# A change to a kernel

A Trainium2 kernel in raw Bass. Each change is traced through the code before it is run; then its result is given, and at the end why.

## The inputs

The reference program's inputs, by name, type and shape:

~~~text
L0_attn_x: float32 [16, 512, 256]
L0_attn_Wqkv: float32 [256, 768]
L0_attn_Wout: float32 [256, 256]
L0_ffn_Wr: float32 [8, 256]
L0_ffn_br: float32 [8]
L0_ffn_Wl1: float32 [8, 256, 1024]
L0_ffn_bl1: float32 [8, 1024]
L0_ffn_Wl2: float32 [8, 512, 256]
L0_ffn_bl2: float32 [8, 256]
L0_ffn_biases_N: float32 [8]
L1_attn_Wq: float32 [256, 256]
L1_attn_bq: float32 [256]
L1_attn_Wk: float32 [256, 256]
L1_attn_bk: float32 [256]
L1_attn_Wv: float32 [256, 256]
L1_attn_bv: float32 [256]
L1_attn_Wo: float32 [256, 256]
L1_attn_bo: float32 [256]
L1_ffn_weight: float32 [256, 256]
~~~

## The kernel

This version passes the check below. Parts that the changes do not touch are left out, as marked.

~~~python
import numpy as np
import concourse.bass as bass
from concourse import mybir
from contextlib import ExitStack
F32 = mybir.dt.float32
F32R = mybir.dt.float32r
BF16 = mybir.dt.bfloat16
I32 = mybir.dt.int32
ALU = mybir.AluOpType
ACT = mybir.ActivationFunctionType
AX = mybir.AxisListType
B, T, D = 16, 512, 256
P = 128
NT = T // P
KC = D // P
H, DH = 16, 16
HG = 4
NG = H // HG
NE, FF = 8, 512
EPS = 1e-5
WINDOW = 128
MASKED = -1e30
STORED = (((0, 3), (0, 2), (0, 1)), ((0, 1), (0, 1), (0, 1), (1, 1), (1, 1), (2, 1)))
STORED_AT = ((0, 3, 5), (0, 1, 2, 3, 4, 5))
NR = 6
VW = DH + 1
RING = 4
ROWS = NR * DH
AUG = ROWS + 2
class Seq:
    def __init__(self, pair, c):
        self.pair, self.c = pair, c
    def __add__(self, n):
        return Seq(self.pair, self.c + n)
    @property
    def slot(self):
        return self.c % 2
    def index(self):
        return self.c if self.pair is None else self.pair * 2 + self.c
    def count(self, per_seq, n=0):
        rest = self.c * per_seq + n
        return max(rest, 0) if self.pair is None else self.pair * (2 * per_seq) + rest
    def slot_count(self, per_use):
        rest = (self.c // 2 + 1) * per_use
        return max(rest, 0) if self.pair is None else self.pair * per_use + rest
def fresh(engine):
    engine.get_value_cache().nocache = True
def bank_steps(first, width):
    out = []
    for b in range(NT):
        w = width(b)
        per = 512 // w
        out += [(b, h, per, first(b), w) for h in range(0, HG, per)]
    return out
def merged(lists):
    out = []
    for items in lists:
        out += items
    return [step for _, _, step in sorted((pos, n, step) for n, (pos, step) in enumerate(out))]
def counted(order, kinds):
    return {st: n for n, st in enumerate(st for st in order if st[0] in kinds)}
held = {}
def attention(nc, name, *args):
    held["attention"] = (name,) + args
def pipeline(nc, name, x_in, x_out, w_all, w_out, tables, biases, window, scale, consts, routed, mixed, ternary_w):
    ident_d, identb_d, masks_d = consts
    if window:
        s_steps = bank_steps(lambda b: max(0, b - 1) * P, lambda b: min(2, b + 1) * P)
        t_steps = bank_steps(lambda b: b * P, lambda b: min(2, NT - b) * P)
    else:
        s_steps = bank_steps(lambda b: 0, lambda b: (b + 1) * P)
        t_steps = bank_steps(lambda b: b * P, lambda b: (NT - b) * P)
    NSG = len(s_steps)
    NS = NSG * NG
    p_width = [w for b, h, per, q0, w in t_steps if h == 0]
    NTAB = tables.shape[0]
    parts_d = nc.dram_tensor(f"{name}_parts_dram", [2, 2, NR, 2, P, T], BF16, kind="Internal").ap()
    def main_steps(i):
        units = [(g, b) for g in range(NG) for b in range(NT)]
        t_of = {b: [k for k, st in enumerate(t_steps) if st[0] == b] for b in range(NT)}
        def scores(u):
            return [(t_steps[k][2] * t_steps[k][4] + 256, ("T", i, u[0], k)) for k in t_of[u[1]]]
        timed = scores(units[0])
        for n, u in enumerate(units):
            nxt = scores(units[n + 1]) if n + 1 < len(units) else []
            timed += nxt[:1] + [(4 * p_width[u[1]], ("PV", i) + u)] + nxt[1:]
        total, at, out = sum(c for c, _ in timed), 0, []
        for c, st in timed:
            out.append(((at + c / 2) / total, st))
            at += c
        return out
    def turn(i):
        s, m, o = i + 1, i + 2, i - 1
        out = []
        if 0 <= i < B:
            out += [(0.05, ("minus", i, 1, 0)), (0.19, ("minus", i, 1, 1))]
            main = main_steps(i)
            out += main
            done = {st[2]: pos for pos, st in main if st[0] == "PV" and st[3] == NT - 1}
            for g in range(NG):
                out.append((done[g] + 0.001, ("sums", i, g)))
                if g < NG - 1:
                    out += [(done[g] + 0.035, ("flip", i, g)), (done[g] + 0.055, ("scale", i, g))]
        if 0 <= o < B:
            out += [(0.02, ("flip", o, NG - 1)), (0.04, ("scale", o, NG - 1)), (0.08, ("back", o, 0)),
                    (0.105, ("back", o, 1)), (0.13, ("out", o, 0)), (0.15, ("out", o, 1)), (0.155, ("add", o, 0)),
                    (0.175, ("add", o, 1))]
            out += [(0.185 + 0.015 * t, ("stats2", o, t)) for t in range(NT)] + [(0.235, ("aggr2", o))]
            if routed:
                out += [(0.28 + 0.02 * t, ("norm2", o, t)) for t in range(NT)]
                out += [(0.18, ("y", o)), (0.54, ("turn2", o, 0)), (0.56, ("turn2", o, 1)), (0.64, ("score", o)),
                        (0.736, ("exp2", o)), (0.842, ("place", o))]
                out += [(0.70 + 0.0142 * k, ("gates", o, k)) for k in range(20)]
            else:
                out += [(0.255 + 0.015 * t, ("norm2", o, t)) for t in range(NT)]
                out += [(0.33, ("turn2", o, 0)), (0.345, ("turn2", o, 1)), (0.39, ("last", o, 0)), (0.405, ("last", o, 1)),
                        (0.42, ("final", o, 0)), (0.435, ("final", o, 1)), (0.44, ("y", o))]
        if routed and 0 <= i - 2 < B:
            out += [(0.20 + 0.055 * k, ("scatter", i - 2, k)) for k in range(2 * NT)]
        if routed:
            for j, at in ((2 * i, 0.14), (2 * i + 1, 0.40)):
                if 0 <= j < NE * NW // WCOLS:
                    out += [(at, ("fetch", j)), (at + 0.16, ("high", j)), (at + 0.17, ("rest", j)), (at + 0.20, ("keep", j))]
            if i == B:
                out.append((0.03, ("pads",)))
        if 0 <= s < B:
            lo, hi = 0.03, 0.97
            out += [(lo + (hi - lo) * (k + 0.5) / NS, ("S", s, k // NSG, k % NSG)) for k in range(NS)]
            out += [(0.01, ("v", s)), (0.035, ("vcopy", s, 0)), (0.055, ("vcopy", s, 1)), (0.575 if mixed else 0.505, ("minus", s, 0, 0)), (0.68, ("minus", s, 0, 1))]
        for n, back in ((m, 1), (m + 1, 0)):
            if not 0 <= n < B or n == m and m and not mixed:
                continue
            if mixed:
                steps = [(0.455, ("load", n)), (1.07, ("aggr", n))]
                for t in range(NT):
                    steps += [(0.60 + 0.02 * t, ("gather", n, 0, t)), (0.76 + 0.03 * t, ("mix", n, 0, t)),
                              (0.78 + 0.03 * t, ("gather", n, 1, t)), (0.91 + 0.025 * t, ("mix", n, 1, t)),
                              (1.0 + 0.015 * t, ("stats", n, t))]
            else:
                steps = [(0.55, ("load", n)), (0.88, ("aggr", n))] + [(0.80 + 0.02 * t, ("stats", n, t)) for t in range(NT)]
            out += [(at - back, st) for at, st in steps if n == 0 and back or n and int(at) == back]
        if biases and 0 <= m < B:
            out.append((0.70, ("shift", m)))
        if biases and m == 0:
            out.append((0.22, ("bias",)))
        if mixed and s == 0:
            out.append((0.0, ("quantise",)))
        if 0 <= m < B:
            out += [(0.12 + 0.015 * t if mixed else 0.125 + 0.015 * t, ("norm", m, t)) for t in range(NT)]
            out += [(0.205, ("turn", m, 0)), (0.22, ("turn", m, 1))]
            for a in range(2):
                p = 0.265 + 0.18 * a if mixed else 0.27 + 0.13 * a
                out += [(p, ("project", m, a)), (p + 0.04, ("rope", m, a, 0)), (p + 0.065, ("rope", m, a, 1)),
                        (p + 0.15, ("part", m, a, 0)), (p + 0.21, ("part", m, a, 1)), (p + 0.27, ("store", m, a))]
            out += [(0.72 + 0.04 * g, ("stack", m, g)) for g in range(NG - 1)] + [(1.0, ("stack", m, NG - 1))]
        return out
    order = []
    for i in range(-2, B + 2):
        order += merged([turn(i)])
    bank_use = counted([st for st in order if not (st[0] in ("turn", "out", "turn2", "last") and st[2])],
                       ("v", "turn", "project", "out", "turn2", "score", "last"))
    flip_use = counted([st for st in order if st[0] != "minus" or st[3]], ("flip", "back", "minus"))
    exps_before = {st: sum(other[0] == "T" for other in order[:n]) for n, st in enumerate(order) if st[0] == "scatter"}
    ctx = ExitStack()
    with ctx:
        def sb(n, shape, dt=F32):
            return ctx.enter_context(nc.sbuf_tensor(f"{name}_{n}", shape, dt))
        semaphores = []
        def give_back():
            nc.clear_and_free_semaphores(semaphores)
            nc.all_engine_barrier()
        ctx.callback(give_back)
        def sem(n):
            semaphores.append(nc.alloc_semaphore(name=f"{name}_{n}"))
            return semaphores[-1]
        bank = [ctx.enter_context(nc.psum_tensor(f"{name}_bank{i}", [P, 512], F32)) for i in range(8)]
        WB, SB_, TB_, PVB, TRB = bank[0:2], bank[2:4], bank[4:6], bank[6], bank[7]
        wh = sb("wh", [P, KC, 3 * D], F32R)
        wl = sb("wl", [P, KC, 3 * D], F32R)
        wo = sb("wo", [P, KC, D])
        tab = sb("tab", [P, NTAB, T])
        ident = sb("ident", [P, P])
        identb = sb("identb", [P, P], BF16)
        mask = sb("mask", [P, 2, 512], BF16)
        smask = sb("smask", [P, 512], BF16)
        junk = sb("junk", [P, 2, 512], BF16)
        if biases:
            bqk = sb("bqk", [P, 4])
            boa = sb("boa", [P, D])
        power = sb("power", [P, NT])
        xt = [sb(f"xt{i}", [P, NT, D]) for i in range(RING)]
        xn = sb("xn", [P, NT, D])
        stats, stats2 = (sb(f"stats{i}", [P, NT, 6]) for i in range(2))
        mv, mv2 = (sb(f"mv{i}", [P, NT, 2]) for i in range(2))
        ve, ve2 = (sb(f"ve{i}", [P, NT]) for i in range(2))
        rstd, rstd2 = (sb(f"rstd{i}", [P, NT]) for i in range(2))
        lean, lean2 = (sb(f"lean{i}", [P, NT]) for i in range(2))
        shift, shift2 = (sb(f"shift{i}", [P, NT]) for i in range(2))
        xh = sb("xh", [P, KC, T], F32R)
        xl = sb("xl", [P, KC, T], F32R)
        rt = sb("rt", [P, 4, T])
        qk = sb("qk", [P, 2, 2, T])
        parts = sb("parts", [P, 2, 3, 2, T], BF16)
        qst = [sb(f"qst{i}", [AUG, H, T], BF16) for i in range(2)]
        kst = [sb(f"kst{i}", [AUG, H, T], BF16) for i in range(2)]
        va = [sb(f"va{i}", [P, NT, H * VW + 32 - VW]) for i in range(2)]
        nmax = sb("nmax", [P, NT, H])
        nparts = [sb(f"nparts{i}", [P, NT, 2, H // 2], BF16) for i in range(2)]
        nmt = [sb(f"nmt{i}", [H, T], BF16) for i in range(2)]
        pr = [sb(f"pr{b}", [P, HG, p_width[b]]) for b in range(NT)]
        ou = sb("ou", [P, T])
        rec = [sb(f"rec{i}", [P, NT, HG]) for i in range(2)]
        on = sb("on", [P, NT, D])
        ot = sb("ot", [P, KC, T])
        bvc = ot[:, 0, 0:KC * P].rearrange("p (c n) -> p c n", c=KC)
        bob = ot[:, 1, 0:D]
        all_ones = ot[:, 1, D:D + P]
        if routed:
            xs, wr_d, br_d, bn_d, below_d, before_d, choice, ws_d, w1_d, w2_d, starts_d, kept = routed
            gate, place, expert, taken = choice
            rn, row, tile_tab, per_expert, yrow, scattered, padded = kept
            ws = sb("ws", [P, 2, WCOLS])
            starts = sb("starts", [P, NE + NE * NE + TILES + NJ])
            base = sb("base", [P, 2, B * NT])
            below = sb("below", [P, NE, NE])
            before = sb("before", [P, P], BF16)
            ones = sb("ones", [P, P], BF16)
            numbers = sb("numbers", [P, NE])
            wr = sb("wr", [P, KC, NE])
            brb = sb("brb", [P, NE])
            bnb = sb("bnb", [P, NE])
            sc = sb("sc", [P, NT, NE])
            bs = sb("bs", [P, NT, NE])
            ex = sb("ex", [P, NT, NE])
            gt = sb("gt", [P, NT, NE, NE])
            ge = sb("ge", [P, NT, NE, NE])
            rank = sb("rank", [P, NT, NE])
            red = sb("red", [P, 4, NT])
            hot = sb("hot", [P, 2, NT, NE])
            picked = sb("picked", [P, 3, 2, NT, NE])
            weight = sb("weight", [P, 2, NT])
            spot = sb("spot", [P, 2, NT])
            who = sb("who", [P, 2, NT])
            chosen = sb("chosen", [P, NT, NE], BF16)
            pos = sb("pos", [P, NT, NE])
        if mixed:
            ys, gate_d, yrow_d = mixed
            gate = sb("gate", [P, 2, B * NT])
            yrow = sb("yrow", [P, 2, B * NT], I32)
            yg = sb("yg", [P, NT, D])
            tern = sb("tern", [P, KC, D])
            factor = sb("factor", [P, 1])
        const_loaded, ident_loaded, index_loaded, w_loaded, ones_loaded = (
            sem(n) for n in ("const_loaded", "ident_loaded", "index_loaded", "w_loaded", "ones_loaded"))
        wh_done, wl_done, fills, ones_done, set_done, bias_step, tern_step = (
            sem(n) for n in ("wh_done", "wl_done", "fills", "ones_done", "set_done", "bias_step", "tern_step"))
        w_raw = rt[:, :, :].rearrange("p n t -> p (n t)")[:, 0:KC * 3 * D].rearrange("p (c n) -> p c n", c=KC)
        loads = [(tab[:, :, :], tables.rearrange("n p t -> p n t")),
                 (identb[:, :], identb_d), (mask[:, :, :], masks_d[:, 2:4, :]),
                 (smask[:, T - 2 * P if window else T - P:T], masks_d[:, 0 if window else 1, 0:2 * P if window else P])]
        by_group = w_out.rearrange("(j p) g n -> j p g n", j=HG)
        for g in range(NG):
            loads.append((wo[g % 2 * HG * DH:(g % 2 + 1) * HG * DH, g // 2, :], by_group[:, 0:DH, g, :]))
        if routed:
            loads += [(below[:, :, :], below_d.partition_broadcast(P)), (before[:, :], before_d),
                      (wr[:, :, :], wr_d), (brb[:, :], br_d.partition_broadcast(P)),
                      (bnb[:, :], bn_d.partition_broadcast(P)), (starts[:, :], starts_d.partition_broadcast(P))]
        if mixed:
            tw, tq = on[:, 0:KC, :], on[:, KC:2 * KC, :]
            inverse, rowsum = (mv2[:, :, :].rearrange("p t n -> p (t n)")[:, n:n + 1] for n in range(2))
            loads.append((tw, ternary_w.rearrange("(c p) n -> p c n", p=P)))
        if biases:
            bq2, bv2, bo2 = biases
            loads += [(bqk[:, :], bq2), (bob, bo2.partition_broadcast(P))]
            loads += [(bvc[:, c, 0:1], bv2[c * P:(c + 1) * P].unsqueeze(1)) for c in range(KC)]
        x_loaded = [sem(f"x_loaded{i}") for i in range(RING)]
        parts_stored = [sem(f"parts_stored{i}") for i in range(2)]
        stack_loaded = [[sem(f"stack_loaded{i}{g}") for g in range(NG)] for i in range(2)]
        nmax_loaded = [[sem(f"nmax_loaded{i}{half}") for half in range(2)] for i in range(2)]
        y_stored = [sem(f"y_stored{i}") for i in range(RING)]
        stats_done, stats2_done = sem("stats_done"), sem("stats2_done")
        var_done, var2_done = sem("var_done"), sem("var2_done")
        ve_done, ve2_done = sem("ve_done"), sem("ve2_done")
        rstd_done, rstd2_done = sem("rstd_done"), sem("rstd2_done")
        shift_done, shift2_done = sem("shift_done"), sem("shift2_done")
        xn_done, xn2_done = sem("xn_done"), sem("xn2_done")
        shifted = sem("shifted")
        exped = sem("exped")
        chosen_done = sem("chosen_done")
        gates_step = sem("gates_step")
        rows_done = sem("rows_done")
        counted_rows = sem("counted_rows")
        ws_loaded, high_done, rest_done, ws_stored = (sem(n) for n in ("ws_loaded", "high_done", "rest_done", "ws_stored"))
        plan_step = sem("plan_step")
        gathered = [sem(f"gathered{t}") for t in range(NT)]
        mixed_in = sem("mixed_in")
        bank_full = [sem(f"bank_full{n}") for n in range(2)]
        bank_free = [sem(f"bank_free{n}") for n in range(2)]
        xh_done = sem("xh_done")
        xl_done = sem("xl_done")
        qk_rotated = sem("qk_rotated")
        part0_done = sem("part0_done")
        rest1_done = sem("rest1_done")
        part1_done = sem("part1_done")
        part2_done = sem("part2_done")
        s_done = sem("s_done")
        max_done = sem("max_done")
        nhigh_done = sem("nhigh_done")
        nparts_done = sem("nparts_done")
        t_done = sem("t_done")
        exp_done = sem("exp_done")
        pv_done = sem("pv_done")
        pv_copied = sem("pv_copied")
        flip_full = sem("flip_full")
        flip_free = sem("flip_free")
        rec_done = sem("rec_done")
        res_done = sem("res_done")
        block = ctx.enter_context(nc.Block())
        @block.sync
        def _(sp):
            if mixed:
                sp.dma_start(yrow[:, :, :], yrow_d).then_inc(index_loaded, 16)
                sp.dma_start(gate[:, :, :], gate_d).then_inc(index_loaded, 16)
            sp.dma_start(xt[0][:, :, :], x_in[0].rearrange("(t p) d -> p t d", p=P)).then_inc(x_loaded[0], 16)
            sp.dma_start(w_raw, w_all).then_inc(w_loaded, 16)
            sp.dma_start(ident[:, :], ident_d).then_inc(ident_loaded, 16)
            for dst, src in loads:
                sp.dma_start(dst, src).then_inc(const_loaded, 16)
            sp.wait_ge(ones_done, 1)
            for i in range(2):
                sp.dma_start(kst[i][ROWS:AUG, :, :], junk[0:2 * H, 0, :]).then_inc(ones_loaded, 16)
            for st in order:
                if st[0] == "fetch":
                    j = st[1]
                    e, c = divmod(j, NW // WCOLS)
                    src = w1_d[e][:, c, :] if c < KC else w2_d[e].rearrange("p c n -> p (c n)")
                    sp.wait_ge(ws_stored, 16 * j)
                    sp.dma_start(ws[:, 1, :], src).then_inc(ws_loaded, 16)
                elif st[0] == "keep":
                    j = st[1]
                    e, c = divmod(j, NW // WCOLS)
                    sp.wait_ge(rest_done, j + 1)
                    sp.dma_start(ws_d[e][:, :, c * WCOLS:(c + 1) * WCOLS], ws[:, :, :]).then_inc(ws_stored, 16)
                elif st[0] == "pads":
                    sp.wait_ge(counted_rows, 1)
                    zeros = ws[:, 0, 0:D].unsqueeze(1).broadcast_to([P, 2 * NT, D])
                    for e in range(NE):
                        n = sp.value_load(per_expert[0:1, e:e + 1], min_val=0, max_val=(B - 1) * T)
                        sp.dma_start(xs[bass.ds(n + e * REGION, 2 * TILE), :].rearrange("(t p) d -> p t d", p=P), zeros)\
                            .then_inc(padded, 16)
                elif st[0] == "load" and st[1]:
                    m = st[1]
                    if m >= RING:
                        sp.wait_ge(y_stored[m % RING], 16 * (m // RING))
                        sp.wait_ge(xn2_done, NT * (m - RING + 1))
                    sp.dma_start(xt[m % RING][:, :, :], x_in[m].rearrange("(t p) d -> p t d", p=P))\
                        .then_inc(x_loaded[m % RING], 16)
                elif st[0] == "store":
                    m, a = st[1:]
                    sp.wait_ge(part2_done, 2 * m + a + 1)
                    for r, (p0, np_) in enumerate(STORED[a]):
                        src = parts[:, a, p0:p0 + np_]
                        dst = parts_d[m % 2, a, STORED_AT[a][r]:STORED_AT[a][r] + np_]
                        sp.dma_start(dst.rearrange("r b p n -> p (r b) n"), src.rearrange("p r b n -> p (r b) n"))\
                            .then_inc(parts_stored[a], 16)
                elif st[0] == "stack":
                    m, g = st[1:]
                    if g == 0:
# ... lines 369 to 391 left out
        def _(pool):
# ... lines 393 to 400 left out
            for st in order:
                if st[0] == "rest":
                    j = st[1]
                    pool.wait_ge(high_done, j + 1)
                    nc.gpsimd.tensor_tensor(ws[:, 1, :].bitcast(F32R), ws[:, 1, :], ws[:, 0, :], ALU.subtract)\
                        .then_inc(rest_done, 1)
                elif st[0] == "aggr":
                    m = st[1]
                    pool.wait_ge(var_done, m + 1)
# ... lines 410 to 427 left out
                elif st[0] == "scatter":
# ... lines 429 to 432 left out
                    if r + 3 < B:
                        pool.wait_ge(stack_loaded[(r + 3) % 2][NG - 1], 32 * ((r + 3) // 2 + 1))
                    pool.wait_ge(exp_done, exps_before[st])
                    pool.indirect_dma_start(
# ... lines 437 to 474 left out
        def _(act):
            act.wait_ge(w_loaded, 16)
            nc.scalar.copy(wh[:, :, :], w_raw).then_inc(wh_done, 1)
            for st in order:
# ... lines 479 to 482 left out
                elif st[0] == "norm":
                    m, t = st[1:]
                    if t == 0:
                        act.wait_ge(shift_done, m + 1)
                        if m:
                            act.wait_ge(bank_full[1], bank_use["turn", m - 1, 0] + 1)
                        if mixed and m >= 4:
                            act.wait_ge(bank_full[1], bank_use["turn2", m - 4, 0] + 1)
                    nc.scalar.activation(xn[:, t, :], xt[m % RING][:, t, :], ACT.Identity,
                                         bias=shift[:, t:t + 1], scale=rstd[:, t:t + 1]).then_inc(xn_done, 1)
                elif st[0] == "norm2":
                    o, t = st[1:]
                    if t == 0:
                        act.wait_ge(shift2_done, o + 1)
                        if o:
                            act.wait_ge(bank_full[1], bank_use["turn2", o - 1, 0] + 1)
                        if routed:
                            act.wait_ge(scattered[o % 2], 16 * 2 * NT * (o // 2))
# ... lines 501 to 503 left out
                    nc.scalar.activation(dst[:, t, :], xt[o % RING][:, t, :], ACT.Identity,
                                         bias=shift2[:, t:t + 1], scale=rstd2[:, t:t + 1]).then_inc(xn2_done, 1)
                elif st[0] == "turn2":
                    o, c = st[1:]
                    act.wait_ge(bank_full[c], bank_use["turn2", o, 0] + 1)
                    act.wait_ge(bank_full[1], bank_use["out", o, 0] + 1)
                    nc.scalar.copy(ot[:, c, :], WB[c][:, :]).then_inc(bank_free[c], 1)
# ... lines 511 to 530 left out
                elif st[0] == "vcopy":
# ... lines 532 to 534 left out
                    if n == 0:
                        act.wait_ge(pv_done, max(0, s - 1) * NG * NT)
                    act.wait_ge(bank_full[n], bank_use["v", s] + 1)
                    nc.scalar.copy(va[s % 2][:, 2 * n:2 * n + 2, 0:H * VW]
# ... lines 539 to 546 left out
                elif st[0] == "T":
# ... lines 548 to 551 left out
                    if h == 0:
                        act.wait_ge(pv_done, max(0, i * NG * NT + (g - 1) * NT + b + 1))
                    nc.scalar.activation(pr[b][:, h:h + per, :],
                                         TB_[at % 2][:, 0:per * w].rearrange("p (h w) -> p h w", h=per),
                                         ACT.Exp, scale=scale).then_inc(exp_done, 1)
                elif st[0] == "sums":
                    i, g = st[1:]
                    at = i * NG + g
                    act.wait_ge(pv_done, i * NG * NT + (g + 1) * NT)
                    if at >= 1:
                        act.wait_ge(flip_full, flip_use["flip", (at - 1) // NG, (at - 1) % NG] + 1)
                    nc.scalar.copy(ou[:, :], PVB[:, :]).then_inc(pv_copied, 1)
                elif st[0] == "back":
# ... lines 565 to 571 left out
        def _(dve):
            GATES = 18
            def by_token(v):
                return v.unsqueeze(2).broadcast_to([P, NT, NE])
            def over(v, axis):
                return v.unsqueeze(axis).broadcast_to([P, NT, NE, NE])
            def choices(v):
                return v.unsqueeze(1).broadcast_to([P, 2, NT, NE])
# ... lines 580 to 589 left out
            for st in order:
# ... lines 591 to 616 left out
                elif st[0] == "stats":
                    m, t = st[1:]
                    if t == 0:
                        dve.wait_ge(x_loaded[m % RING], 16 * (m // RING + 1))
                    if mixed:
                        dve.wait_ge(mixed_in, NT * (2 * m + 1) + t + 1)
                    nc.vector.bn_stats(stats[:, t, :], xt[m % RING][:, t, :]).then_inc(stats_done, 1)
                elif st[0] == "aggr":
                    m = st[1]
                    dve.wait_ge(stats_done, NT * (m + 1))
# ... lines 627 to 647 left out
                elif st[0] == "aggr2":
# ... lines 649 to 653 left out
                    last.then_inc(var2_done, 1)
                elif st[0] == "final":
                    o, n = st[1:]
                    dve.wait_ge(bank_full[n], bank_use["last", o, 0] + 1)
# ... lines 658 to 816 left out
                elif st[0] == "scale":
                    i, g = st[1:]
                    at = i * NG + g
                    by_head = TRB[:, :].rearrange("p (t j r) -> p t j r", t=NT, j=HG)
                    dve.wait_ge(flip_full, flip_use["flip", i, g] + 1)
# ... lines 822 to 843 left out
                def then(instruction):
                    done[0] += 1
                    instruction.then_inc(plan_step, 1)
                    dve.wait_ge(plan_step, done[0])
                def by_expert(v, n):
                    return v.unsqueeze(2).broadcast_to([P, n, NE])
                def experts_of(v, n):
                    return v.unsqueeze(1).broadcast_to([P, n, NE])
                def room(*shape):
                    n = int(np.prod(shape))
                    v = on[:, :, :].rearrange("p t d -> p (t d)")[:, cut[0]:cut[0] + n]
                    cut[0] += n
                    return v if len(shape) == 1 else v.rearrange("p (i j) -> p i j", j=shape[1])
# ... lines 857 to 892 left out
        def _(pe):
            def product(out, lhs, rhs, n):
                k = 0
                for c in range(KC):
                    for l, r in ((0, 0), (1, 0), (0, 1)):
                        last = nc.tensor.matmul(out, lhs[l](c), rhs[r](c), start=(k == 0), stop=(k == 3 * KC - 1))
                        k += 1
                return last
            def mask_it(out, rhs):
                return nc.tensor.matmul(out, identb[:, :], rhs, start=False, stop=True, skip_group_check=True)
            pe.wait_ge(ident_loaded, 16)
            for st in order:
# ... lines 905 to 913 left out
                elif st[0] == "turn":
# ... lines 915 to 920 left out
                    last.then_inc(bank_full[c], 1)
                elif st[0] == "turn2":
                    o, c = st[1:]
                    pe.wait_ge(xn2_done, NT * (o + 1))
                    pe.wait_ge(bank_free[c], bank_use["turn2", o, 0])
                    src = rn[o % 2] if routed else xn
                    for t in range(NT):
# ... lines 928 to 949 left out
                elif st[0] == "last":
# ... lines 951 to 954 left out
                    if n == 0:
                        pe.wait_ge(bank_free[1], bank_use["turn2", o, 0] + 1)
                    for t in range(2 * n, 2 * n + 2):
                        for c in range(KC):
# ... lines 959 to 1030 left out
                elif st[0] == "PV":
                    i, g, b = st[1:]
                    if b == 0:
                        pe.wait_ge(pv_copied, i * NG + g)
                    if (g, b) == (0, 0):
                        for n in range(2):
# ... lines 1037 to 1044 left out
                elif st[0] == "flip":
                    i, g = st[1:]
                    pe.wait_ge(pv_copied, i * NG + g + 1)
                    pe.wait_ge(flip_free, flip_use[st])
                    for t in range(NT):
# ... lines 1050 to 1067 left out
TILE = T
REGION = B * T + TILE
TILES = (2 * B * T + NE * (TILE - 1)) // TILE
FC = FF // P
NJ = B * T // TILE
NW = KC * 2 * FF + FC * D
WCOLS = 2 * FF
def turns_of_two(fori, step, count):
    step(None, Seq(None, 0))
    step(Seq(None, 0), Seq(None, 1))
    step(Seq(None, 1), Seq(None, 2))
    with fori(1, (count - 1) // 2 - 1) as pair:
        for c in range(2):
            step(Seq(pair, c), Seq(pair, c + 1))
    for c in range(count - 3, count - 1):
        step(Seq(None, c), Seq(None, c + 1))
    step(Seq(None, count - 1), None)
def route(nc, x_in, xs, wr_d, br_d, bn_d, below_d, before_d, ident_d, choice):
    held["routed"] = (xs, wr_d, br_d, bn_d, below_d, before_d, choice)
def experts(nc, xs, ys, w1_d, b1_d, w2_d, b2_d, starts_d, ident_d, choice, yrow):
    gate, place, expert, taken = choice
    gate_d = nc.dram_tensor("gate_dram", [P, 2, B * NT], F32, kind="Internal").ap()
    yrow_d = nc.dram_tensor("yrow_dram", [P, 2, B * NT], I32, kind="Internal").ap()
    ws_d = nc.dram_tensor("ws_dram", [NE, P, 2, NW], F32, kind="Internal").ap()
    held["choice"] = (gate_d, yrow_d)
    ctx = ExitStack()
    with ctx:
        def sb(n, shape, dt=F32):
            return ctx.enter_context(nc.sbuf_tensor(f"e_{n}", shape, dt))
        def sem(n):
            return ctx.enter_context(nc.semaphore(f"e_{n}"))
# ... lines 1099 to 1106 left out
        bank = [ctx.enter_context(nc.psum_tensor(f"e_bank{i}", [P, 512], F32)) for i in range(8)]
        AB, BB, YB, TB = bank[0:2], bank[2:4], bank[4:6], bank[6:8]
# ... lines 1109 to 1121 left out
        def first(slot, low):
            return w[slot][:, low, 0:N1].bitcast(F32R).rearrange("p (c n) -> p c n", c=KC)
        def second(slot, low):
            return w[slot][:, low, N1:].bitcast(F32R).rearrange("p (c n) -> p c n", c=FC)
# ... lines 1126 to 1142 left out
        with nc.Block() as block:
            @block.sync
            def _(sp):
                def rows_of(m, r):
                    sp.wait_ge(transposed, m.count(KC))
                    sp.sem_inc(carrier, 1)
                    sp.dma_start(xg[:, :, :], xs[bass.ds(r, TILE), :].rearrange("(t p) d -> p t d", p=P))\
                        .then_inc(x_loaded, 16)
# ... lines 1151 to 1163 left out
                def expert_of(m):
                    return sp.value_load(tab[0:1, 0, bass.ds(m.index(), 1)], min_val=0, max_val=NE - 1)
                def row_of(m):
                    return sp.value_load(tab[0:1, 1, bass.ds(m.index(), 1)], min_val=0, max_val=NE * REGION - TILE)
                def step(s, m):
                    fresh(sp)
                    if m and s:
                        after = m + 1
                        final = isinstance(after.index(), int) and after.index() == TILES
                        e = expert_of(m)
                        r = None if final else row_of(after)
                        weights_of(m, e, None if final else lambda: rows_of(after, r))
                    elif m:
                        e, r0, r1 = expert_of(m), row_of(m), row_of(m + 1)
# ... lines 1178 to 1189 left out
                def store(s):
                    pool.wait_ge(y_done, s.count(2, 2))
                    pool.sem_inc(carrier, 1)
                    pool.dma_start(ys[bass.ds(s.index() * TILE, TILE), :].rearrange("(t p) d -> p t d", p=P),
                                   yt[:, :, :]).then_inc(y_stored, 16)
                def step(s, m):
                    fresh(pool)
                    if s and not (isinstance(s.index(), int) and s.index() == 0):
                        store(s + -1)
                    if s and not m:
                        store(s)
# ... lines 1201 to 1223 left out
                def outputs(s):
                    dve.wait_ge(y_stored, s.count(16))
                    for n in range(2):
                        dve.wait_ge(y_projected, s.count(2, n + 1))
                        nc.vector.tensor_tensor(yt[:, 2 * n:2 * n + 2, :],
                                                YB[n][:, :].rearrange("p (t d) -> p t d", t=2),
                                                b2[s.slot][:, :].unsqueeze(1).broadcast_to([P, 2, D]), ALU.add)\
                            .then_inc(y_done, 1)
# ... lines 1232 to 1254 left out
                def hidden(s, f):
                    pe.wait_ge(silu_done, s.count(FC, f - 1))
                    pe.wait_ge(gf_done, s.count(FC, f - 1))
                    for out, col in ((AB[f % 2], f * P), (BB[f % 2], FF + f * P)):
                        p = 0
                        for kc in range(KC):
                            for low, x in ((0, xh), (1, xh), (0, xl)):
                                last = nc.tensor.matmul(out[:, :], first(s.slot, low)[:, kc, col:col + P],
                                                        x[s.slot][:, kc, :], start=(p == 0), stop=(p == 3 * KC - 1))
                                p += 1
                    last.then_inc(ab_done, 1)
# ... lines 1266 to 1303 left out
def combine(nc, x_in, x_out, ys, gate, yrow):
    held["mixed"] = (x_in, ys)
def ternary(nc, x_in, x_out, w_d, ident_d):
    name, _, _, w_all, w_out, tables, biases, window, scale, consts = held["attention"]
    x1, ys = held["mixed"]
    pipeline(nc, name, x1, x_out, w_all, w_out, tables, biases, window, scale, consts, None,
             (ys,) + held["choice"], w_d)
def rotary_tables():
    theta = (1.0 / 10000.0 ** (np.arange(DH // 2, dtype=np.float32) / np.float32(DH // 2))).astype(np.float32)
    f = np.arange(T, dtype=np.float32)[:, None] * theta[None, :]
    return np.stack([np.repeat(g(f).T, H, axis=0) for g in (np.cos, np.sin)]).astype(np.float32)
def xpos_tables():
    inv = (1.0 / 10000.0 ** (np.arange(0, DH, 2, dtype=np.float32) / np.float32(DH))).astype(np.float32)
# ... lines 1317 to 1323 left out
    for s in (full, (np.float32(1.0) / full).astype(np.float32)):
        for odd in range(2):
            for g in (np.cos, np.sin):
                out.append(np.repeat((g(f) * s[:, odd::2]).T, H, axis=0))
    return np.stack(out).astype(np.float32)
def masks():
    r, c = np.arange(P)[:, None], np.arange(P)[None, :]
    lower = np.where(c <= r, 0.0, MASKED)
    before = np.where(c > r, 0.0, MASKED)
    return np.stack([np.tile(m, (1, 512 // m.shape[1])) for m in (
        np.concatenate([before, lower], 1), lower,
        np.concatenate([lower.T, before.T], 1), lower.T)], 1).astype(mybir.dt.np(BF16))
def chunked(w):
    return np.ascontiguousarray(w.reshape(KC, P, -1).transpose(1, 0, 2))
def kernel(**inputs):
# ... lines 1339 to 1344 left out
    def padded_out(w):
        out = np.zeros((NG, HG, 32, D), np.float32)
        out[:, :, :DH] = w.reshape(NG, HG, DH, D)
        return np.ascontiguousarray(out.reshape(NG, P, D).transpose(1, 0, 2))
    wqkv = a["L0_attn_Wqkv"]
    w0 = np.concatenate([wqkv[:, :D][:, by_halves], wqkv[:, D:2 * D][:, by_halves], wqkv[:, 2 * D:]], 1)
    w1 = np.concatenate([a["L1_attn_Wq"].T[:, by_parity], a["L1_attn_Wv"].T[:, by_parity], a["L1_attn_Wk"].T], 1)
    bqk = np.stack([a["L1_attn_bq"][by_parity][:P], a["L1_attn_bq"][by_parity][P:],
                    a["L1_attn_bv"][by_parity][:P], a["L1_attn_bv"][by_parity][P:]], 1)
    arrays = {
# ... lines 1355 to 1359 left out
        "wr": chunked(a["L0_ffn_Wr"].T), "br": a["L0_ffn_br"], "bn": a["L0_ffn_biases_N"],
        "we1": np.stack([chunked(w) for w in a["L0_ffn_Wl1"]]),
        "be1": np.ascontiguousarray(a["L0_ffn_bl1"].reshape(NE, 2 * FC, P).transpose(0, 2, 1)),
        "we2": np.ascontiguousarray(a["L0_ffn_Wl2"].reshape(NE, FC, P, D).transpose(0, 2, 1, 3)),
# ... lines 1364 to 1372 left out
    d = {k: nc.dram_tensor(f"in_{k}", v.shape, mybir.dt.from_np(v.dtype), kind="ExternalInput").ap()
         for k, v in arrays.items()}
    out = nc.dram_tensor("out", [B, T, D], F32, kind="ExternalOutput").ap()
    x1, x2, x3 = (nc.dram_tensor(n, [B, T, D], F32, kind="Internal").ap() for n in ("x1", "x2", "x3"))
    consts = (d["ident"], d["identb"], d["masks"])
    attention(nc, "a0", d["x"], x1, d["w0"], d["wo0"], d["tab0"], None, True, DH ** -0.5, consts)
    xs = nc.dram_tensor("xs", [NE * REGION, D], F32, kind="Internal").ap()
    ys = nc.dram_tensor("ys", [TILES * TILE, D], F32, kind="Internal").ap()
    with ExitStack() as ctx:
        gate, place, expert = (ctx.enter_context(nc.sbuf_tensor(n, [P, 2, B * NT], F32))
                               for n in ("gate", "place", "expert"))
        taken = ctx.enter_context(nc.sbuf_tensor("taken", [P, NE], F32))
        yrow = ctx.enter_context(nc.sbuf_tensor("yrow", [P, 2, B * NT], I32))
# ... lines 1386 to 1395 left out
~~~

## The check

Each version is built for the chip and then run in the instruction-level simulator with its race detector on. The run must end, and the outputs must be finite and agree with the reference within bounds. A version can fail by a data race, a semaphore race, a deadlock, NaN or inf, wrong values, a read of memory that it has not written, or a refusal by the build. The simulator fills memory that was never written with NaN and refuses most reads of bytes that still belong to an earlier tile.

## Change 1, to the kernel above

~~~diff
--- before.py
+++ after.py
@@ -113,8 +113,8 @@
                 out += [(0.70 + 0.0142 * k, ("gates", o, k)) for k in range(20)]
             else:
                 out += [(0.255 + 0.015 * t, ("norm2", o, t)) for t in range(NT)]
-                out += [(0.33, ("turn2", o, 0)), (0.345, ("turn2", o, 1)), (0.39, ("last", o, 0)), (0.405, ("last", o, 1)),
-                        (0.42, ("final", o, 0)), (0.435, ("final", o, 1)), (0.44, ("y", o))]
+                out += [(0.355, ("turn2", o, 0)), (0.37, ("turn2", o, 1)), (0.41, ("last", o, 0)), (0.42, ("last", o, 1)),
+                        (0.435, ("final", o, 0)), (0.445, ("final", o, 1)), (0.45, ("y", o))]
         if routed and 0 <= i - 2 < B:
             out += [(0.20 + 0.055 * k, ("scatter", i - 2, k)) for k in range(2 * NT)]
         if routed:
@@ -131,7 +131,7 @@
             if not 0 <= n < B or n == m and m and not mixed:
                 continue
             if mixed:
-                steps = [(0.455, ("load", n)), (1.07, ("aggr", n))]
+                steps = [(0.48, ("load", n)), (1.07, ("aggr", n))]
                 for t in range(NT):
                     steps += [(0.60 + 0.02 * t, ("gather", n, 0, t)), (0.76 + 0.03 * t, ("mix", n, 0, t)),
                               (0.78 + 0.03 * t, ("gather", n, 1, t)), (0.91 + 0.025 * t, ("mix", n, 1, t)),
@@ -149,7 +149,7 @@
             out += [(0.12 + 0.015 * t if mixed else 0.125 + 0.015 * t, ("norm", m, t)) for t in range(NT)]
             out += [(0.205, ("turn", m, 0)), (0.22, ("turn", m, 1))]
             for a in range(2):
-                p = 0.265 + 0.18 * a if mixed else 0.27 + 0.13 * a
+                p = 0.265 + 0.19 * a if mixed else 0.27 + 0.13 * a
                 out += [(p, ("project", m, a)), (p + 0.04, ("rope", m, a, 0)), (p + 0.065, ("rope", m, a, 1)),
                         (p + 0.15, ("part", m, a, 0)), (p + 0.21, ("part", m, a, 1)), (p + 0.27, ("store", m, a))]
             out += [(0.72 + 0.04 * g, ("stack", m, g)) for g in range(NG - 1)] + [(1.0, ("stack", m, NG - 1))]
~~~

### Trace

1. The diff, in order.
   - Hunk 1, in the non-routed branch of `turn`, moves `turn2` to 0.355 and 0.37, `last` to 0.41 and 0.42, `final` to 0.435 and 0.445, and `y` to 0.45. It touches `WB`, `bank_full`/`bank_free`, `ot`, `xt` and `y_stored`.
   - Hunk 2 moves the mixed `load` from 0.455 to 0.48 (`xt[m % RING]`, `x_loaded`).
   - Hunk 3 moves the mixed `project(m, 1)` from 0.445 to 0.455. Its `rope`, `part` and `store` steps follow (`WB`, `qk`, `parts`, `parts_d`, `parts_stored[1]`).

2. Who is affected? `ternary` calls `pipeline` with `routed` None and `mixed` set, so all three hunks act there. The routed layer takes `if routed:` and the non-mixed offset `0.27 + 0.13 * a`, so its order is unchanged.

3. Do the uses of the work banks change order? The positions in a turn are now `v` 0.01, `out` 0.13, `turn` 0.205, `project(m,0)` 0.265, `turn2` 0.355, `last` 0.41, `project(m,1)` 0.455. Before they were 0.01, 0.13, 0.205, 0.265, 0.33, 0.39, 0.445. The sequence is the same, so `bank_use` gives the same numbers. `rope(m,0,1)` is at 0.33, ahead of `turn2`. `final(o,1)` at 0.445 is ahead of `project(m,1)` at 0.455. The bank handover therefore has no inversion among the printed positions.

4. Can `load` overwrite an `xt` slot still being used? With `at` = 0.48, `int(at)` is 0, so the step is kept for `back` = 0, where n = i + 3. With i = 1, n = 4 reuses slot 0, last held by o = 0. `y(0)` is at 0.45 of that turn and the load at 0.48. The load performs `sp.wait_ge(y_stored[m % RING], 16 * (m // RING))`, which is 16 for n = 4, and waits `xn2_done` for 4 * 1. The store and the normalisation are both ordered ahead of it. The first `gather` of the same n is at 0.60, still later. This closes.

5. Where do the descendants of `project(m,1)` land? With p = 0.265 + 0.19 = 0.455:
   - `rope` is at 0.495 and 0.52.
   - `part` is at 0.605 and 0.665.
   - `store(m,1)` is at 0.725.
   
   Before, p = 0.445 and the store was at 0.715. For a = 0 the store stays at 0.535.

6. Does that store cross a neighbour? The line `(0.72 + 0.04 * g, ("stack", m, g))` puts `stack(m,0)` at 0.72. Before, 0.715 came before 0.72. Now 0.725 comes after it. `merged` sorts by position inside the turn, so in every turn with 0 <= m < B the order reads `stack(m,0)`, `store(m,1)`, `stack(m,1)` at 0.76.

7. Are both steps on one queue? Both branches, `elif st[0] == "store":` and `elif st[0] == "stack":`, stand in the `block.sync` function, and that function walks `order` in sequence. The sync engine thus reaches `stack(m,0)` before it has issued the a = 1 DMAs that increment `parts_stored[1]`. `STORED[1]` has six entries, so six DMAs, 96 increments per m, remain behind it.

8. Does the stack need them? The body after `if g == 0:` is left out. A stack step fills both operands: `stack_loaded` is counted as 32 per use, two DMAs, and the targets are `qst` and `kst`. Their rows come from `parts_d[m % 2, a]` for a = 0 and a = 1. The semaphores `parts_stored[a]` exist to guard that read. The Trainium skill's DMA page says a DMA reading what an earlier one wrote must have its issuer wait on the completion semaphore. A wait on `parts_stored[1]` at the `g == 0` entry would be for 96 * (m + 1).

9. First trip, i = -2, m = 0: sync stores a = 0 at 0.535, then enters `stack(0,0)` wanting `parts_stored[1]` at 96. The value is 0, and the only increments are later on this same queue. The wait can never be met. The tensor engine then lacks `stack_loaded` for its scores, and everything behind stops. Were no such wait present, the stack would read `parts_d` rows not yet stored; the semaphore's existence and the `g == 0` entry make the blocking wait the far likelier reading.

10. Forecast: the bank order and `xt` reuse hold. The inversion of `store(m,1)` and `stack(m,0)` is met on every schedule, at the first sequence of the second layer, and the sync queue should block on itself. An unordered read of the DRAM parts is the lesser alternative, as the exact wait is not printed.

Verdict before the run: it deadlocks (chance of passing: 3 in 100).

### Result

The version deadlocked.

~~~text
DeadlockException: Deadlock detected!
simulate(): machine quiescent with 5 timeline(s) still parked — deadlock:
  Core 0: SP waits for an instruction of its own.
  The program has branches, so an instruction said to be still to come may never run.
  Core 0: SP is stuck at I-17540 (EventSemaphore, just before kernel.py:374): a1_parts_stored1 (Sem141) is 0 and must be >= 96. SP I-17544 (DMACopy, kernel.py:364) would add 16, but comes 3 instructions after this wait, on the same engine; 95 more instructions would add to it.
  Core 0: ACT is stuck at I-19185 (EventSemaphore, just before kernel.py:491): a1_shift_done (Sem166) is 1 and must be >= 2. PL I-18196 (TensorTensor, kernel.py:416) would add 1, but comes 4 instructions after I-18190, where PL is stuck; 14 more instructions would add to it.
  Core 0: PL is stuck at I-18190 (EventSemaphore, just before kernel.py:411): a1_var_done (Sem160) is 1 and must be >= 2. DVE I-21978 (BNStatsAggregate, kernel.py:629) would add 1, but comes 8 instructions after I-21967, where DVE is stuck; 14 more instructions would add to it.
  Core 0: PE is stuck at I-25113 (EventSemaphore, just before kernel.py:997): a1_stack_loaded00 (Sem142) is 0 and must be >= 32. SP I-17541 (DMACopy, kernel.py:374) would add 16, but comes 1 instruction after I-17540, where SP is stuck; 15 more instructions would add to it.
  ... the rest is left out
~~~

## Trying a fix

Steps 6 to 9 found it: SP's own wait for `a1_parts_stored1` (0, needs 96) precedes the six stores of `("store", m, 1)`. The ACT, PL and PE lines name other waits. Repair must restore 0.715, before `stack(m,0)` at 0.72; moving the store leaves `project` and every stack alone.

~~~diff
--- before.py
+++ after.py
@@ -152,5 +152,5 @@
                 p = 0.265 + 0.19 * a if mixed else 0.27 + 0.13 * a
                 out += [(p, ("project", m, a)), (p + 0.04, ("rope", m, a, 0)), (p + 0.065, ("rope", m, a, 1)),
-                        (p + 0.15, ("part", m, a, 0)), (p + 0.21, ("part", m, a, 1)), (p + 0.27, ("store", m, a))]
+                        (p + 0.15, ("part", m, a, 0)), (p + 0.21, ("part", m, a, 1)), (p + 0.27 - 0.01 * a, ("store", m, a))]
             out += [(0.72 + 0.04 * g, ("stack", m, g)) for g in range(NG - 1)] + [(1.0, ("stack", m, NG - 1))]
         return out
~~~

The mixed store lands at 0.455 + 0.27 - 0.01 = 0.715, after `part(m,1,1)` at 0.665 and ahead of `stack(m,0)`, so its increments come before the wait. The other layer's store moves from 0.67 to 0.66, crossing no printed sync step. No count changes. The remaining risk is the later `rope` and `part` steps against left-out waits, for example `part(m,1,0)` now following the first `gather`; that seems small. Chance of passing: 88 in 100.

The patched version passed the check.

The run confirms that putting the a = 1 store back ahead of the first stack ends the deadlock; it was not run on a chip. The patch cures the fault and keeps the later `project(m, 1)`. It gives up the store's share of that shift. The exact 0.715 was not required, as the try said: the wait needs only that the store come ahead of `stack(m,0)` at 0.72. It also moves the routed layer's a = 1 store, which needed no mending: an offset applied only under `mixed` would leave that layer alone.

## Why change 1 failed

An engine cannot pass its own earlier wait to reach an increment that stands behind it. That rule comes from the message together with the code's order. Before the change the table's positions protected these lines, by a margin of 0.005. A chip would hang too: the Trainium skill's page on debugging hangs lists unsatisfiable semaphore waits as a cause.

The trace in hindsight. The forecast was right, and steps 5 to 7 decided it. Step 8 guessed at the left-out body of the stack branch, and step 9 built on that guess; the message confirms the wait and its count. This settles the doubt left in step 10 about an unordered read: the wait is present. Steps 3 and 4 cleared the bank and `xt` moves; the patched version keeps those moves and passes, which agrees.

To carry over. When a step that increments a semaphore, or one that waits for it, is moved in a schedule table, recompute the positions of all steps derived from it. Check that each increment still precedes, on its own engine, the wait that needs it. Where the increment is on another engine, check that it does not itself depend, through a chain of waits, on something behind that wait.
